# A change to a kernel

A Trainium2 kernel in Tile for eight cores. Each change is traced through the code before it is run; then its result is given, and at the end why.

## The inputs

From the reference program:

~~~python
kernel_name = 'mk_flamingo_gated_d1_seqx_r8_c80437'
~~~

The reference program's inputs, by name, type and shape, before any split over the cores:

~~~text
x: bfloat16 [4, 256, 128]
ctx_1024: bfloat16 [4, 512, 128]
g_xattn: bfloat16 [1]
g_ffn: bfloat16 [1]
L0_xattn_Wq: bfloat16 [1024, 128]
L0_xattn_bq: bfloat16 [1024]
L0_xattn_Wk: bfloat16 [1024, 128]
L0_xattn_bk: bfloat16 [1024]
L0_xattn_Wv: bfloat16 [1024, 128]
L0_xattn_bv: bfloat16 [1024]
L0_xattn_Wo: bfloat16 [128, 1024]
L0_xattn_bo: bfloat16 [128]
L0_ffn_router_w: bfloat16 [8, 128]
L0_ffn_w_gate: bfloat16 [8, 128, 256]
L0_ffn_w_up: bfloat16 [8, 128, 256]
L0_ffn_w_down: bfloat16 [8, 256, 128]
L0_ffn_sw_gate: bfloat16 [128, 256]
L0_ffn_sw_up: bfloat16 [128, 256]
L0_ffn_sw_down: bfloat16 [256, 128]
L0_ffn_gate_w: bfloat16 [1, 128]
~~~

## The kernel

This version passes the check below.

~~~python
import concourse.bass as bass
import concourse.tile as tile
from concourse import mybir
from concourse.masks import make_identity
F32 = mybir.dt.float32
F16 = mybir.dt.float16
BF16 = mybir.dt.bfloat16
ALU = mybir.AluOpType
ACTF = mybir.ActivationFunctionType
def input_shard_spec():
    return {
        "x": (("core_a", "core_b"), "hbm", None),
        "ctx_1024": (("core_a", "core_b"), None, None),
    }
def kernel(tc, ins, outs):
    nc = tc.nc
    out = outs[0]
    with (
        tc.sbuf_pool(name="w", bufs=1) as wp,
        tc.sbuf_pool(name="s", bufs=2) as sp,
        tc.psum_pool(name="psS", bufs=2) as pps,
        tc.psum_pool(name="psG", bufs=4) as ppg,
        tc.manual_schedule(engines={mybir.EngineType.PE, mybir.EngineType.DVE, mybir.EngineType.Activation}),
    ):
        def gbank(dt=F32, name="g"):
            return ppg.tile([128, 512], dt, name=name, tag="g")
        x_sb = wp.tile([128, 128], BF16, name="x_sb")
        cT = wp.tile([128, 4, 128], BF16, name="cT")
        wq = wp.tile([128, 4, 2, 128], BF16, name="wq")
        wk = wp.tile([128, 4, 2, 128], BF16, name="wk")
        wvT = wp.tile([128, 1024], BF16, name="wvT")
        woT = wp.tile([128, 8, 128], BF16, name="woT")
        bqd = wp.tile([128, 8], BF16, name="bqd")
        bvT = wp.tile([128, 8], BF16, name="bvT")
        bo_c = wp.tile([128, 1], BF16, name="bo_c")
        rwT = wp.tile([128, 9], BF16, name="rwT")
        gg = wp.tile([128, 2], BF16, name="gg")
        wg = wp.tile([128, 9, 256], BF16, name="wg")
        wu = wp.tile([128, 9, 256], BF16, name="wu")
        wd = wp.tile([128, 9, 2, 128], BF16, name="wd")
        def load_qk(eng, dst, n, k):
            src = ins[n].rearrange("(j p r) e -> p j (r e)", j=4, r=2)[64 * k:64 * k + 64]
            eng.dma_start(out=dst[64 * k:64 * k + 64].rearrange("p j r e -> p j (r e)"), in_=src)
        nc.gpsimd.dma_start(out=bqd[:].rearrange("p (j r) -> p j r", r=2),
                            in_=ins["L0_xattn_bq"].rearrange("(j p r) -> p j r", j=4, r=2))
        nc.sync.dma_start(out=x_sb[:], in_=ins["x"][0])
        load_qk(nc.scalar, wk, "L0_xattn_Wk", 0)
        load_qk(nc.sync, wq, "L0_xattn_Wq", 0)
        nc.scalar.preload_act_table_set("natural_log_exp_and_others")
        nc.sync.dma_start_transpose(out=cT[:].rearrange("e c k -> e (c k)"), in_=ins["ctx_1024"][0])
        load_qk(nc.sync, wk, "L0_xattn_Wk", 1)
        load_qk(nc.sync, wq, "L0_xattn_Wq", 1)
        nc.sync.dma_start_transpose(out=wvT[:], in_=ins["L0_xattn_Wv"][:, :])
        nc.sync.dma_start_transpose(out=woT[:], in_=ins["L0_xattn_Wo"][:, :])
        nc.sync.dma_start(out=wg[:, 0:8, :], in_=ins["L0_ffn_w_gate"].rearrange("e d f -> d e f"))
        nc.sync.dma_start(out=wg[:, 8, :], in_=ins["L0_ffn_sw_gate"][:, :])
        nc.sync.dma_start(out=wu[:, 0:8, :], in_=ins["L0_ffn_w_up"].rearrange("e d f -> d e f"))
        nc.sync.dma_start(out=wu[:, 8, :], in_=ins["L0_ffn_sw_up"][:, :])
        nc.sync.dma_start(out=wd[:, 0:8], in_=ins["L0_ffn_w_down"].rearrange("e (p t) d -> p e t d", t=2))
        nc.sync.dma_start(out=wd[:, 8], in_=ins["L0_ffn_sw_down"].rearrange("(p t) d -> p t d", t=2))
        zz = wp.tile([128, 512], BF16, name="zz")
        nc.vector.memset(zz[:], 0.0)
        eps = wp.tile([128, 1], F32, name="eps")
        nc.vector.memset(eps[:], 1e-5)
        ident = wp.tile([128, 128], BF16, name="ident")
        make_identity(nc, ident[:])
        ident16 = wp.tile([128, 128], F16, name="ident16")
        nc.gpsimd.tensor_copy(ident16[:], ident[:])
        gmask = wp.tile([128, 4], BF16, name="gmask")
        nc.gpsimd.memset(gmask[:], 1.0)
        nc.gpsimd.affine_select(out=gmask[:], in_=gmask[:], compare_op=ALU.is_ge, fill=0.0, base=0,
                                pattern=[[-32, 4]], channel_multiplier=1)
        nc.gpsimd.affine_select(out=gmask[:], in_=gmask[:], compare_op=ALU.is_ge, fill=0.0, base=31,
                                pattern=[[32, 4]], channel_multiplier=-1)
        for i, g in ((0, "g_xattn"), (1, "g_ffn")):
            nc.gpsimd.dma_start(out=gg[:, i:i + 1], in_=ins[g][:].unsqueeze(0).to_broadcast([128, 1]))
        nc.gpsimd.dma_start(out=bvT[:], in_=ins["L0_xattn_bv"].rearrange("(b p) -> p b", p=128))
        nc.gpsimd.dma_start(out=bo_c[:], in_=ins["L0_xattn_bo"][:].unsqueeze(1))
        nc.gpsimd.dma_start(out=rwT[:, 0:8], in_=ins["L0_ffn_router_w"].rearrange("e d -> d e"))
        nc.gpsimd.dma_start(out=rwT[:, 8:9], in_=ins["L0_ffn_gate_w"].rearrange("e d -> d e"))
        vaug = wp.tile([128, 4, 16, 65], BF16, name="vaug")
        nc.gpsimd.memset(vaug[:, :, :, 64:65], 1.0)
        def warm(n, width=512):
            pw = pps.tile([128, 2, 512], F32, name="pwarm", tag="S")
            for _ in range(n):
                nc.tensor.matmul(pw[:, 0, 0:width], lhsT=zz[:, 0:128], rhs=zz[:, 0:width], start=True, stop=True)
        warm(7)
        def layernorm(dst, src, name):
            st = sp.tile([128, 6], F32, name=f"st{name}")
            mv = sp.tile([128, 2], F32, name=f"mv{name}")
            rs = sp.tile([128, 1], F32, name=f"rs{name}")
            nc.vector.bn_stats(st[:], src)
            nc.vector.bn_aggr(mv[:], st[:])
            nc.scalar.activation(rs[:], mv[:, 1:2], ACTF.Ln, bias=eps[:])
            nc.scalar.activation(rs[:], rs[:], ACTF.Exp, scale=-0.5)
            nc.vector.tensor_scalar(dst, src, mv[:, 0:1], rs[:], ALU.subtract, ALU.mult)
        xn = wp.tile([128, 128], F16, name="xn")
        layernorm(xn[:], x_sb[:], "1")
        xnT = wp.tile([128, 128], F16, name="xnT")
        pt = gbank(F16, "pt")
        nc.tensor.transpose(pt[:, 0:128], xn[:], ident16[:])
        nc.vector.tensor_copy(xnT[:], pt[:, 0:128])
        m_sb = wp.tile([128, 4, 4, 128], F16, name="m_sb")
        def mmat(k):
            pms = [gbank(F32, f"pm{a}") for a in range(2)]
            for j in range(4):
                for r in range(2):
                    for a in range(2):
                        sl = slice(64 * k + 32 * a, 64 * k + 32 * a + 32)
                        nc.tensor.matmul(pms[a][:, j * 128:(j + 1) * 128], lhsT=wq[sl, j, r, :],
                                         rhs=wk[sl, j, r, :], start=(r == 0), stop=(r == 1))
            nc.scalar.copy(m_sb[:, 2 * k].rearrange("p a b -> p (a b)"), pms[0][:])
            nc.vector.tensor_copy(m_sb[:, 2 * k + 1].rearrange("p a b -> p (a b)"), pms[1][:])
        bqz = wp.tile([128, 4, 8], BF16, name="bqz")
        btil = wp.tile([128, 4, 4], F32, name="btil")
        def bias_q(k):
            sl = slice(64 * k, 64 * k + 64)
            pbt = gbank(F32, "pbt")
            for j in range(4):
                for r in range(2):
                    nc.tensor.matmul(pbt[:, 2 * j:2 * j + 2], lhsT=wk[sl, j, r, :],
                                     rhs=bqz[sl, 2 * k:2 * k + 2, 2 * j + r], start=(r == 0), stop=(r == 1))
            nc.vector.tensor_copy(btil[:, :, 2 * k:2 * k + 2], pbt[:, 0:8].rearrange("p (j a) -> p j a", a=2))
        def vproj(k, c, eng):
            pv = gbank(F32, "pv")
            nc.tensor.matmul(pv[:], lhsT=cT[:, c, :], rhs=wvT[:].rearrange("e (j b) -> e j b", j=4)[:, :, 128 * k:128 * k + 128],
                             start=True, stop=True)
            eng(vaug[:, c].rearrange("p (j a) d -> p j a d", a=4)[:, :, 2 * k:2 * k + 2, 0:64],
                pv[:].rearrange("p (j a d) -> p j a d", j=4, a=2))
        qt = wp.tile([128, 4, 4, 128], F16, name="qt")
        o_sb = wp.tile([128, 4, 2, 128], F16, name="o_sb")
        oT = wp.tile([128, 4, 2, 128], F16, name="oT")
        rinv = wp.tile([128, 16], F32, name="rinv")
        P = [wp.tile([128, 4, 512], BF16, name=f"P{g}") for g in range(4)]
        def qtil(g):
            k, u = g // 2, g % 2
            pq = gbank(F32, "pq")
            for i in range(4):
                nc.tensor.matmul(pq[:, i * 128:(i + 1) * 128], lhsT=m_sb[:, 2 * k + i % 2, 2 * u + i // 2, :],
                                 rhs=xnT[:], start=True, stop=True)
            nc.vector.tensor_tensor(
                out=qt[:, g].rearrange("p (j a) q -> p j a q", a=2),
                in0=pq[:].rearrange("p (j a q) -> p j a q", j=2, a=2),
                in1=btil[:, 2 * u:2 * u + 2, 2 * k:2 * k + 2].unsqueeze(3).to_broadcast([128, 2, 2, 128]), op=ALU.add)
        def scores(g, ch):
            ps = pps.tile([128, 2, 512], F32, name="ps", tag="S")
            for cc in range(2):
                nc.tensor.matmul(ps[:, cc, :], lhsT=cT[:, 2 * ch + cc, :], rhs=qt[:, g].rearrange("p j q -> p (j q)"),
                                 start=True, stop=True)
            nc.scalar.activation(P[g][:, 2 * ch:2 * ch + 2, :], ps[:], ACTF.Exp, scale=0.125)
        def av(g):
            k, u = g // 2, g % 2
            po = gbank(F32, "po")
            pov = po[:, 0:260].rearrange("p (i d) -> p i d", i=4)
            for i in range(4):
                h = (2 * u + i // 2) * 4 + 2 * k + i % 2
                for c in range(4):
                    nc.tensor.matmul(pov[:, i, :], lhsT=P[g][:, c, i * 128:(i + 1) * 128], rhs=vaug[:, c, h, :],
                                     start=(c == 0), stop=(c == 3))
            rs = rinv[:, g * 4:g * 4 + 4]
            nc.vector.reciprocal(rs, pov[:, :, 64])
            nc.vector.tensor_tensor(out=o_sb[:, 2 * u:2 * u + 2, k, :].rearrange("p j (a d) -> p j a d", a=2),
                                    in0=pov[:, :, 0:64].rearrange("p (j a) d -> p j a d", a=2),
                                    in1=rs.rearrange("p (j a) -> p j a", a=2).unsqueeze(3).to_broadcast([128, 2, 2, 64]),
                                    op=ALU.mult)
        def o_T(g):
            k, u = g // 2, g % 2
            pw = gbank(F16, "pw")
            for j in range(2):
                nc.tensor.transpose(pw[:, j * 128:(j + 1) * 128], o_sb[:, 2 * u + j, k, :], ident16[:])
            nc.vector.tensor_copy(oT[:, 2 * u:2 * u + 2, k, :], pw[:, 0:256].rearrange("p (j b) -> p j b", j=2))
        x1 = wp.tile([128, 128], F32, name="x1")
        tg = wp.tile([128, 3], F32, name="tg")
        vc, sc = nc.vector.tensor_copy, nc.scalar.copy
        mmat(0)
        nc.vector.tensor_tensor(out=bqz[:], in0=bqd[:].unsqueeze(1).to_broadcast([128, 4, 8]),
                                in1=gmask[:].unsqueeze(2).to_broadcast([128, 4, 8]), op=ALU.mult)
        bias_q(0)
        warm(2)
        qtil(0)
        qtil(1)
        mmat(1)
        scores(0, 0)
        scores(0, 1)
        bias_q(1)
        qtil(2)
        vproj(0, 0, vc)
        vproj(0, 1, sc)
        scores(1, 0)
        vproj(0, 2, vc)
        vproj(0, 3, vc)
        scores(1, 1)
        qtil(3)
        scores(2, 0)
        av(0)
        vproj(1, 0, vc)
        scores(2, 1)
        o_T(0)
        av(1)
        vproj(1, 1, sc)
        vproj(1, 2, vc)
        scores(3, 0)
        o_T(1)
        vproj(1, 3, vc)
        scores(3, 1)
        pcv = gbank(F32, "pcv")
        for b in range(8):
            nc.tensor.matmul(pcv[:, 0:1], lhsT=woT[:, b, :], rhs=bvT[:, b:b + 1], start=(b == 0), stop=(b == 7))
        cvec = wp.tile([128, 1], F16, name="cvec")
        nc.vector.tensor_tensor(out=cvec[:], in0=pcv[:, 0:1], in1=bo_c[:], op=ALU.add)
        nc.scalar.activation(tg[:, 0:2], gg[:], ACTF.Exp, scale=2.0)
        nc.vector.tensor_scalar_add(tg[:, 0:2], tg[:, 0:2], 1.0)
        nc.vector.reciprocal(tg[:, 0:2], tg[:, 0:2])
        nc.vector.tensor_scalar(tg[:, 0:2], tg[:, 0:2], -2.0, 1.0, ALU.mult, ALU.add)
        nc.vector.tensor_scalar(tg[:, 2:3], tg[:, 1:2], 0.5, None, ALU.mult)
        av(2)
        o_T(2)
        pao = gbank(F32, "pao")
        nc.tensor.matmul(pao[:, 0:128], lhsT=cvec[:].to_broadcast([128, 128]), rhs=ident16[:], start=True, stop=False)
        def oproj(g):
            k, u = g // 2, g % 2
            for j in (2 * u, 2 * u + 1):
                nc.tensor.matmul(pao[:, 0:128], lhsT=oT[:, j, k, :], rhs=woT[:, 2 * j + k, :],
                                 start=False, stop=(g == 3 and j == 3))
        oproj(0)
        oproj(1)
        av(3)
        oproj(2)
        o_T(3)
        oproj(3)
        nc.vector.scalar_tensor_tensor(x1[:], pao[:, 0:128], tg[:, 0:1], x_sb[:], ALU.mult, ALU.add)
        tc.no_sync_barrier()
        xn2 = wp.tile([128, 128], F16, name="xn2")
        layernorm(xn2[:], x1[:], "2")
        warm(7)
        xn2T = wp.tile([128, 128], F16, name="xn2T")
        pt2 = gbank(F16, "pt2")
        nc.tensor.transpose(pt2[:, 0:128], xn2[:], ident16[:])
        nc.vector.tensor_copy(xn2T[:], pt2[:, 0:128])
        pl = gbank(F32, "pl")
        nc.tensor.matmul(pl[:, 0:9], lhsT=xn2T[:], rhs=rwT[:], start=True, stop=True)
        pairs = [(0, 1), (2, 3), (4, 5), (6, 7), (8,)]
        pgu, s_sb, h_sb, py = {}, {}, {}, {}
        def gate_up(k):
            if k == 2:
                pgu[k] = [gbank(F32, "pgg"), gbank(F32, "pgu")]
            else:
                pp = pps.tile([128, 2, 512], F32, name="pg", tag="S")
                pgu[k] = [pp[:, 0], pp[:, 1]]
            for gu, w in ((0, wg), (1, wu)):
                for i, e in enumerate(pairs[k]):
                    wv_ = w[:, e, :].rearrange("p (f t) -> p t f", t=2)
                    for t in range(2):
                        o = (i * 2 + t) * 128
                        nc.tensor.matmul(pgu[k][gu][:, o:o + 128], lhsT=wv_[:, t, :], rhs=xn2T[:], start=True, stop=True)
        def silu(k):
            n = len(pairs[k]) * 256
            s_sb[k] = wp.tile([128, 512], BF16, name=f"s_sb{k}")
            nc.scalar.activation(s_sb[k][:, 0:n], pgu[k][0][:, 0:n], ACTF.Silu)
        def glu(k):
            n = len(pairs[k]) * 256
            h_sb[k] = wp.tile([128, 512], BF16, name=f"h_sb{k}")
            nc.vector.tensor_tensor(out=h_sb[k][:, 0:n], in0=pgu[k][1][:, 0:n], in1=s_sb[k][:, 0:n], op=ALU.mult)
        def down(k):
            if k % 2 == 0:
                py["t"] = gbank(F32, "py")
            for i, e in enumerate(pairs[k]):
                o2 = (k % 2) * 256 + i * 128
                py[e] = py["t"][:, o2:o2 + 128]
                for t in range(2):
                    o = (i * 2 + t) * 128
                    nc.tensor.matmul(py[e], lhsT=h_sb[k][:, o:o + 128], rhs=wd[:, e, t, :], start=(t == 0), stop=(t == 1))
        gate_up(0)
        gate_up(1)
        gate_up(2)
        m8 = wp.tile([128, 8], F32, name="m8")
        nc.vector.max(m8[:], pl[:, 0:8])
        dl = wp.tile([128, 8], F32, name="dl")
        nc.vector.tensor_scalar(dl[:], pl[:, 0:8], m8[:, 0:1], None, ALU.subtract)
        keep = wp.tile([128, 8], F32, name="keep")
        nc.vector.tensor_scalar(keep[:], pl[:, 0:8], m8[:, 1:2], None, ALU.is_ge)
        th = wp.tile([128, 9], F32, name="th")
        nc.scalar.activation(th[:, 8:9], pl[:, 8:9], ACTF.Tanh, scale=0.5)
        silu(0)
        nc.scalar.activation(th[:, 0:8], dl[:], ACTF.Tanh, scale=0.5)
        silu(1)
        silu(2)
        glu(0)
        down(0)
        gate_up(3)
        den = wp.tile([128, 8], F32, name="den")
        nc.vector.tensor_scalar(den[:], th[:, 0:8], -1.0, 1.0, ALU.mult, ALU.add)
        rden = wp.tile([128, 8], F32, name="rden")
        nc.vector.reciprocal(rden[:], den[:])
        glu(1)
        down(1)
        gate_up(4)
        silu(3)
        silu(4)
        ee = wp.tile([128, 8], F32, name="ee")
        ssum = wp.tile([128, 1], F32, name="ssum")
        nc.vector.scalar_tensor_tensor(ee[:], th[:, 0:8], 1.0, rden[:], ALU.add, ALU.mult, accum_out=ssum[:])
        cw = wp.tile([128, 9], F32, name="cw")
        nc.vector.tensor_scalar(cw[:, 8:9], th[:, 8:9], tg[:, 2:3], tg[:, 2:3], ALU.mult, ALU.add)
        nc.vector.reciprocal(ssum[:], ssum[:])
        ek = wp.tile([128, 8], F32, name="ek")
        nc.vector.tensor_tensor(out=ek[:], in0=ee[:], in1=keep[:], op=ALU.mult)
        nc.vector.tensor_scalar(cw[:, 0:8], ek[:], ssum[:], tg[:, 1:2], ALU.mult, ALU.mult)
        def act_y(e):
            ys = wp.tile([128, 128], F32, name=f"ys{e}")
            nc.scalar.activation(ys[:], py[e], ACTF.Copy, scale=cw[:, e:e + 1])
            return ys
        def pool_add(a, b, name):
            r = wp.tile([128, 128], F32, name=name)
            nc.gpsimd.tensor_tensor(out=r[:], in0=a[:], in1=b[:], op=ALU.add)
            return r
        def dve_y(e, acc, dt=F32):
            r = wp.tile([128, 128], dt, name=f"acc{e}")
            nc.vector.scalar_tensor_tensor(r[:], py[e], cw[:, e:e + 1], acc[:], ALU.mult, ALU.add)
            return r
        glu(2)
        down(2)
        pa = act_y(0)
        pa = pool_add(pa, act_y(1), "pa1")
        pa = pool_add(pa, act_y(2), "pa2")
        pa = pool_add(pa, act_y(3), "pa3")
        glu(3)
        down(3)
        glu(4)
        down(4)
        acc = dve_y(4, x1)
        acc = dve_y(5, acc)
        acc = dve_y(6, acc)
        acc = dve_y(7, acc)
        accp = wp.tile([128, 128], F32, name="accp")
        nc.vector.tensor_tensor(out=accp[:], in0=acc[:], in1=pa[:], op=ALU.add)
        res = dve_y(8, accp, BF16)
        every = wp.tile([128, 8, 128], BF16, name="every")
        with tc.collective(replica_groups=[list(range(8))], shared_outs=[every[:]], sems=1) as cc:
            (recv,) = cc.sems
            cc.remote_dma_broadcast_einops(every[:], res[:], remote_sem=recv, repeat="R p f -> S p R f")
            cc.wait_inc(recv, 16, acquire=[every[:]])
        nc.sync.dma_start(out=out.rearrange("a (s p) e -> p (a s) e", p=128), in_=every[:])
~~~

## The check

Each version is built for the chip and then run in the instruction-level simulator with its race detector on. The run must end, and the outputs must be finite and agree with the reference within bounds. A version can fail by a data race, a semaphore race, a deadlock, NaN or inf, wrong values, a read of memory that it has not written, or a refusal by the build. The simulator fills memory that was never written with NaN and refuses most reads of bytes that still belong to an earlier tile. Tile gives a tile its slot at its first write; tiles of one tag take their slots in the order in which the code first writes them, while other ready work may be reordered; a deadlock over slots is found when the kernel is built.

## Change 1, to the kernel above

~~~diff
--- before.py
+++ after.py
@@ -41,8 +41,6 @@
         def load_qk(eng, dst, n, k):
             src = ins[n].rearrange("(j p r) e -> p j (r e)", j=4, r=2)[64 * k:64 * k + 64]
             eng.dma_start(out=dst[64 * k:64 * k + 64].rearrange("p j r e -> p j (r e)"), in_=src)
-        nc.gpsimd.dma_start(out=bqd[:].rearrange("p (j r) -> p j r", r=2),
-                            in_=ins["L0_xattn_bq"].rearrange("(j p r) -> p j r", j=4, r=2))
         nc.sync.dma_start(out=x_sb[:], in_=ins["x"][0])
         load_qk(nc.scalar, wk, "L0_xattn_Wk", 0)
         load_qk(nc.sync, wq, "L0_xattn_Wq", 0)
@@ -72,6 +70,8 @@
                                 pattern=[[-32, 4]], channel_multiplier=1)
         nc.gpsimd.affine_select(out=gmask[:], in_=gmask[:], compare_op=ALU.is_ge, fill=0.0, base=31,
                                 pattern=[[32, 4]], channel_multiplier=-1)
+        nc.gpsimd.dma_start(out=bqd[:].rearrange("p (j r) -> p j r", r=2),
+                            in_=ins["L0_xattn_bq"].rearrange("(j p r) -> p j r", j=4, r=2))
         for i, g in ((0, "g_xattn"), (1, "g_ffn")):
             nc.gpsimd.dma_start(out=gg[:, i:i + 1], in_=ins[g][:].unsqueeze(0).to_broadcast([128, 1]))
         nc.gpsimd.dma_start(out=bvT[:], in_=ins["L0_xattn_bv"].rearrange("(b p) -> p b", p=128))
@@ -109,8 +109,11 @@
                         sl = slice(64 * k + 32 * a, 64 * k + 32 * a + 32)
                         nc.tensor.matmul(pms[a][:, j * 128:(j + 1) * 128], lhsT=wq[sl, j, r, :],
                                          rhs=wk[sl, j, r, :], start=(r == 0), stop=(r == 1))
-            nc.scalar.copy(m_sb[:, 2 * k].rearrange("p a b -> p (a b)"), pms[0][:])
-            nc.vector.tensor_copy(m_sb[:, 2 * k + 1].rearrange("p a b -> p (a b)"), pms[1][:])
+            return pms
+        def m_evac(k, pms, u=None):
+            js = slice(0, 4) if u is None else slice(2 * u, 2 * u + 2)
+            for a, eng in ((0, nc.scalar.copy), (1, nc.vector.tensor_copy)):
+                eng(m_sb[:, 2 * k + a, js], pms[a][:].rearrange("p (j b) -> p j b", j=4)[:, js])
         bqz = wp.tile([128, 4, 8], BF16, name="bqz")
         btil = wp.tile([128, 4, 4], F32, name="btil")
         def bias_q(k):
@@ -148,15 +151,20 @@
                 nc.tensor.matmul(ps[:, cc, :], lhsT=cT[:, 2 * ch + cc, :], rhs=qt[:, g].rearrange("p j q -> p (j q)"),
                                  start=True, stop=True)
             nc.scalar.activation(P[g][:, 2 * ch:2 * ch + 2, :], ps[:], ACTF.Exp, scale=0.125)
-        def av(g):
+        avp = {}
+        def av(g, cs=(0, 1, 2, 3)):
             k, u = g // 2, g % 2
-            po = gbank(F32, "po")
+            if 0 in cs:
+                avp[g] = gbank(F32, "po")
+            po = avp[g]
             pov = po[:, 0:260].rearrange("p (i d) -> p i d", i=4)
-            for i in range(4):
-                h = (2 * u + i // 2) * 4 + 2 * k + i % 2
-                for c in range(4):
+            for c in cs:
+                for i in range(4):
+                    h = (2 * u + i // 2) * 4 + 2 * k + i % 2
                     nc.tensor.matmul(pov[:, i, :], lhsT=P[g][:, c, i * 128:(i + 1) * 128], rhs=vaug[:, c, h, :],
                                      start=(c == 0), stop=(c == 3))
+            if 3 not in cs:
+                return
             rs = rinv[:, g * 4:g * 4 + 4]
             nc.vector.reciprocal(rs, pov[:, :, 64])
             nc.vector.tensor_tensor(out=o_sb[:, 2 * u:2 * u + 2, k, :].rearrange("p j (a d) -> p j a d", a=2),
@@ -172,14 +180,22 @@
         x1 = wp.tile([128, 128], F32, name="x1")
         tg = wp.tile([128, 3], F32, name="tg")
         vc, sc = nc.vector.tensor_copy, nc.scalar.copy
-        mmat(0)
+        pm0 = mmat(0)
+        warm(1)
         nc.vector.tensor_tensor(out=bqz[:], in0=bqd[:].unsqueeze(1).to_broadcast([128, 4, 8]),
                                 in1=gmask[:].unsqueeze(2).to_broadcast([128, 4, 8]), op=ALU.mult)
+        m_evac(0, pm0, 0)
         bias_q(0)
-        warm(2)
         qtil(0)
+        m_evac(0, pm0, 1)
         qtil(1)
-        mmat(1)
+        pm1 = mmat(1)
+        m_evac(1, pm1)
+        nc.scalar.activation(tg[:, 0:2], gg[:], ACTF.Exp, scale=2.0)
+        nc.vector.tensor_scalar_add(tg[:, 0:2], tg[:, 0:2], 1.0)
+        nc.vector.reciprocal(tg[:, 0:2], tg[:, 0:2])
+        nc.vector.tensor_scalar(tg[:, 0:2], tg[:, 0:2], -2.0, 1.0, ALU.mult, ALU.add)
+        nc.vector.tensor_scalar(tg[:, 2:3], tg[:, 1:2], 0.5, None, ALU.mult)
         scores(0, 0)
         scores(0, 1)
         bias_q(1)
@@ -208,11 +224,6 @@
             nc.tensor.matmul(pcv[:, 0:1], lhsT=woT[:, b, :], rhs=bvT[:, b:b + 1], start=(b == 0), stop=(b == 7))
         cvec = wp.tile([128, 1], F16, name="cvec")
         nc.vector.tensor_tensor(out=cvec[:], in0=pcv[:, 0:1], in1=bo_c[:], op=ALU.add)
-        nc.scalar.activation(tg[:, 0:2], gg[:], ACTF.Exp, scale=2.0)
-        nc.vector.tensor_scalar_add(tg[:, 0:2], tg[:, 0:2], 1.0)
-        nc.vector.reciprocal(tg[:, 0:2], tg[:, 0:2])
-        nc.vector.tensor_scalar(tg[:, 0:2], tg[:, 0:2], -2.0, 1.0, ALU.mult, ALU.add)
-        nc.vector.tensor_scalar(tg[:, 2:3], tg[:, 1:2], 0.5, None, ALU.mult)
         av(2)
         o_T(2)
         pao = gbank(F32, "pao")
@@ -224,14 +235,16 @@
                                  start=False, stop=(g == 3 and j == 3))
         oproj(0)
         oproj(1)
-        av(3)
+        av(3, (0, 1))
         oproj(2)
+        av(3, (2, 3))
         o_T(3)
         oproj(3)
         nc.vector.scalar_tensor_tensor(x1[:], pao[:, 0:128], tg[:, 0:1], x_sb[:], ALU.mult, ALU.add)
         tc.no_sync_barrier()
         xn2 = wp.tile([128, 128], F16, name="xn2")
         layernorm(xn2[:], x1[:], "2")
+        nc.scalar.preload_act_table_set("silu_and_others")
         warm(7)
         xn2T = wp.tile([128, 128], F16, name="xn2T")
         pt2 = gbank(F16, "pt2")
@@ -323,21 +336,26 @@
         pa = act_y(0)
         pa = pool_add(pa, act_y(1), "pa1")
         pa = pool_add(pa, act_y(2), "pa2")
-        pa = pool_add(pa, act_y(3), "pa3")
         glu(3)
         down(3)
+        acc = dve_y(3, x1)
         glu(4)
         down(4)
-        acc = dve_y(4, x1)
-        acc = dve_y(5, acc)
-        acc = dve_y(6, acc)
+        pa = pool_add(pa, act_y(5), "pa5")
+        pb = act_y(6)
+        acc = dve_y(4, acc)
+        accp = wp.tile([128, 128], F32, name="accp")
+        nc.vector.tensor_tensor(out=accp[:], in0=pb[:], in1=pa[:], op=ALU.add)
         acc = dve_y(7, acc)
-        accp = wp.tile([128, 128], F32, name="accp")
-        nc.vector.tensor_tensor(out=accp[:], in0=acc[:], in1=pa[:], op=ALU.add)
+        accq = wp.tile([128, 128], F32, name="accq")
+        nc.vector.tensor_tensor(out=accq[:], in0=acc[:], in1=accp[:], op=ALU.add)
+        accp = accq
         res = dve_y(8, accp, BF16)
-        every = wp.tile([128, 8, 128], BF16, name="every")
+        every = wp.tile([64, 8, 2, 128], BF16, name="every")
         with tc.collective(replica_groups=[list(range(8))], shared_outs=[every[:]], sems=1) as cc:
             (recv,) = cc.sems
-            cc.remote_dma_broadcast_einops(every[:], res[:], remote_sem=recv, repeat="R p f -> S p R f")
+            cc.remote_dma_broadcast_einops(every[:], res[:].rearrange("(p t) f -> p t f", t=2), remote_sem=recv,
+                                           repeat="R p t f -> S p R t f")
             cc.wait_inc(recv, 16, acquire=[every[:]])
-        nc.sync.dma_start(out=out.rearrange("a (s p) e -> p (a s) e", p=128), in_=every[:])
+        nc.sync.dma_start(out=out.rearrange("a (s p t) e -> p (a s) (t e)", p=64, t=2),
+                          in_=every[:].rearrange("p r t f -> p r (t f)"))
~~~

### Trace

**Step 1. The hunks in order.**
- The `bqd` load moves later on the gpsimd queue, after the `gmask` selects.
- `mmat` now returns its two "g" banks. `m_evac(k, pms, u)` copies them to `m_sb`, whole or by halves of j.
- `av(g, cs)` keeps its bank in `avp[g]`, swaps the loops to c outer and i inner, and can stop before c=3. It touches one "g" bank, columns 0–259.
- The main sequence has `warm(1)` after `mmat(0)`, split evacuations, and the `tg` chain moved up.
- `av(3)` is split around `oproj(2)`.
- An activation-table preload of `silu_and_others` follows the second layernorm.
- - The tail re-divides the nine expert terms over ScalarE, GpSimd and VectorE, with new tiles `accq`, `acc3`, `pa5`, `ys5` and `ys6`.
- `every` becomes [64, 8, 2, 128]. `res` is sent as `(p t) f -> p t f`, and the final store is re-indexed.

**Step 2. The moved `bqd` load.** Is it still written before it is read? The only reader is the `bqz` product, later in the code. Its `in0=bqd[:]` is a tracked tile read, so it waits for the DMA. The write stays ahead in program order.

**Step 3. `m_evac` halves.** With u=0, `js` is 0:2. `qtil(0)` has k=0, u=0 and reads `m_sb[:, i % 2, i // 2]`, that is j 0 and 1 of both a. These are exactly the bytes that `m_evac(0, pm0, 0)` wrote. `qtil(1)` reads j 2 and 3, written by `m_evac(0, pm0, 1)` just before it. The k=1 call copies all four j. Each source is a PSUM fp32 view [128, 2 or 4, 128] and each destination has the same shape in fp16 SBUF, so ScalarE and VectorE may both run it.

**Step 4. "g" slots at the start.** Can four buffers deadlock while `pm0` is held longer? First writes run `pt`, `pm0`, `pm1`, `pbt`, which fill four slots. `qtil(0)`'s `pq` takes `pt`'s slot, free after the `xnT` copy. `qtil(1)`'s `pq` can take the slot of `pm0`, whose last read is in `m_evac(0, pm0, 1)`, issued before it. The DVE order is evacuate half, `btil`, `qt` 0, evacuate half, `qt` 1, and no entry waits on a later one. `mmat(1)` then takes slots already drained. No cycle forms.

**Step 5. The `tg` chain.** Its ScalarE `Exp` reads `gg`, filled by two gpsimd DMAs that precede it in the code. `tg` is next read at `x1` and in `cw`, both later. The Exp set is already loaded. This is only a placement change.

**Step 6. `av` with the loops swapped.** Four groups i=0..3 share one bank: `pov = po[:, 0:260]`, 65 fp32 columns each, all 128 partitions. Every group opens with `start=(c == 0)`. Can four groups stay open in one bank?

The Trainium skill, in the PSUM page, states that a first-flag matmul clears the written bits of the whole 2 KiB bank over the quadrants it writes, not only its own columns. A later matmul without the flag overwrites where the bit is clear and adds where it is set.

By hand for `av(0)`, cs = (0,1,2,3):
- c=0, i=0: clears the bank, writes columns 0–64, sets their bits.
- c=0, i=1: clears the bank again, so bits 0–64 are gone; writes 65–129.
- c=0, i=2: clears again; writes 130–194.
- c=0, i=3: clears again; writes 195–259. Only these bits stay set.
- c=1, i=0: no flag, bits 0–64 clear, so it overwrites. The c=0 partial sum is lost.
- c=1, i=1 and i=2: the same loss.
- c=1, i=3: bits set, so it adds correctly.
- c=2 and c=3: all bits are now set and all groups add.

At the end i=3 holds four chunks, while i=0, 1 and 2 hold chunks 1–3 only. Before the change i was outer, so each group finished before the next start cleared its bits.

**Step 7. Does the normaliser hide it?** Column 64 of each group is the sum of weights through `vaug[..., 64:65]` = 1.0, and it loses c=0 too. The quotient is therefore a finite softmax over keys 128–511 instead of 0–511. No NaN arises, but three of four heads in every `av` call ignore a quarter of the context: 12 of 16 heads. That feeds `o_sb`, `oproj`, `x1` and the router, where a top-2 choice can also flip.

**Step 8. `av(3)` split.** `oproj(2)` runs between the halves but writes `pao`, another bank, so it does not touch these bits. The loss already occurs in the first half. `avp[3]` is read last after c=3, so its slot stays held. `pcv`, `pao` and the short-lived `pw` tiles fit beside it.

**Step 9. The preload.** Ln and Exp of the second layernorm precede it; Tanh and Silu follow. Whether the named set holds both is not listed in the Trainium skill, so nothing is rested on it.

**Step 10. Tail coverage.** `pa` = 0+1+2+5, `pb` = 6, `acc` = x1+3+4+7, and 8 comes last. All nine experts and `x1` enter once. `act_y(5)` reads the tile written by `down(2)`, and `pb` reads expert 6 from `down(3)`; both are issued earlier. Slots run `pt2`, `pl`, `pgg`, `pgu`, then three `py` tiles reusing `pt2`, `pl` and `pgg`, each with its readers already issued. GpSimd's adds touch SBUF only. `down` finishes each group before the next start, so its bank is sound.

**Step 11. The collective.** Token 2p+t of rank R goes to `every[p, R, t]`, and the store `a (s p t) e` returns it to s·128+2p+t; the shapes agree. The source view of `res` steps one partition in its second dimension. The DMA page of the Trainium skill says such a pattern mis-addresses when it reaches the DGE as is. Whether the einops helper splits it into separate descriptors is not printed, so this remains a second, open risk.

**Step 12. Weighing.** The fault of step 6 occurs on every schedule, since PE order is fixed. The likeliest outcome is finite outputs outside the bounds. The doubts are whether the gated attention term is small enough to slip under the bounds, and whether the builder objects to the split-partition source.

Verdict before the run: it gives wrong values (chance of passing: 12 in 100).

### Result

The version was refused by the build.

~~~text
AssertionError: an SBUF operand that walks partition rows in a dim other than its first is built with AP.rearrange_multi_partition, not passed as a plain AP: AP(tensor=Tile(name='acc8_615', shape=VecI64([128, 128]), dtype=dt.bfloat16, base_partition=0, manual_sbuf_range=None, manual_base_name=None, donated_from=None), offset=0, ap=[[256, 64], [128, 2], [1, 128]], const_val=None, runtime_checks=(), dep_tracking_offset=None)
~~~

## Trying a fix

Step 11 left this risk open: `acc8_615`, [128, 128] bfloat16, is `res`, and [256, 64], [128, 2], [1, 128] is its `(p t) f` view, so the source needs the named builder. Step 6's cleared partial sums are mended too: only c=0, i=0 may start the shared bank.

~~~diff
--- before.py
+++ after.py
@@ -163,5 +163,5 @@
                     h = (2 * u + i // 2) * 4 + 2 * k + i % 2
                     nc.tensor.matmul(pov[:, i, :], lhsT=P[g][:, c, i * 128:(i + 1) * 128], rhs=vaug[:, c, h, :],
-                                     start=(c == 0), stop=(c == 3))
+                                     start=(c == 0 and i == 0), stop=(c == 3))
             if 3 not in cs:
                 return
@@ -355,5 +355,5 @@
         with tc.collective(replica_groups=[list(range(8))], shared_outs=[every[:]], sems=1) as cc:
             (recv,) = cc.sems
-            cc.remote_dma_broadcast_einops(every[:], res[:].rearrange("(p t) f -> p t f", t=2), remote_sem=recv,
+            cc.remote_dma_broadcast_einops(every[:], res[:].rearrange_multi_partition("(p t) f -> p t f", t=2), remote_sem=recv,
                                            repeat="R p t f -> S p R t f")
             cc.wait_inc(recv, 16, acquire=[every[:]])
~~~

The builder that the message names declares the second partition dimension openly, and the destination and store keep their layout. In `av`, the first matmul clears all 512 columns' bits; the next three c=0 matmuls overwrite clear bits, and the twelve later ones add. The main risk is that `rearrange_multi_partition` takes other arguments or that the broadcast refuses its result; a smaller one is a fault behind the build refusal. Chance of passing: 76 in 100.

The patched version stopped with an error in the simulator.

~~~text
concourse.bass_interp.WorkerFailure: Worker process crashed during simulation: 1 (exit code 1), 2 (exit code 1), 3 (exit code 1), 4 (exit code 1), 5 (exit code 1), 6 (exit code 1), 7 (exit code 1), 8 (exit code 1)
Worker 1 raised RuntimeError: I-335: start=False matmul into po_321 outside an open accumulation group in that PSUM bank (none started, already stopped, or the data belongs to another group): missing start=True?
(The other workers' errors are in this exception's `raised`, and on stderr.)
~~~

### A second try, on top of the first

The build refusal is gone; the new message shows that the first patch fell short in `av`. `po_321` is a bank of `av`. The patched loop starts once, on 65 columns for c=0, i=0, and then sets `stop=(c == 3)` for each i. So i=1 at c=0 goes without a start to columns that the starting matmul did not name, and after i=0 stops at c=3, three more start=False matmuls follow in the bank. The message does not say which place it met; "already stopped" fits the matmuls after the stop. Change 1 interleaved the four groups. The repair has to give one group over all 260 columns, opened before and closed after the sixteen matmuls. Zero products from `zz` do that and keep c outer and the split `av(3)`; restoring i as outer would not support that split.

~~~diff
--- before.py
+++ after.py
@@ -157,4 +157,5 @@
             if 0 in cs:
                 avp[g] = gbank(F32, "po")
+                nc.tensor.matmul(avp[g][:, 0:260], lhsT=zz[:, 0:128], rhs=zz[:, 0:260], start=True, stop=False)
             po = avp[g]
             pov = po[:, 0:260].rearrange("p (i d) -> p i d", i=4)
@@ -163,7 +164,8 @@
                     h = (2 * u + i // 2) * 4 + 2 * k + i % 2
                     nc.tensor.matmul(pov[:, i, :], lhsT=P[g][:, c, i * 128:(i + 1) * 128], rhs=vaug[:, c, h, :],
-                                     start=(c == 0 and i == 0), stop=(c == 3))
+                                     start=False, stop=False)
             if 3 not in cs:
                 return
+            nc.tensor.matmul(po[:, 0:260], lhsT=zz[:, 0:128], rhs=zz[:, 0:260], start=False, stop=True)
             rs = rinv[:, g * 4:g * 4 + 4]
             nc.vector.reciprocal(rs, pov[:, :, 64])
~~~

The opening product writes zeros and sets the bits of columns 0 to 259, sixteen matmuls add, and a zero product over the same columns closes the group before VectorE reads. `pao` already stays open while another bank is written, so the split `av(3)` is no new case. No slot is added. What remains is whether the simulator accepts narrower additions within a wider group, and a later fault in the tail or broadcast that this error hid. Chance of passing: 84 in 100.

The patched version passed the check.

The run confirms both parts together: the named builder's view gives right values, and `av` passes as one group. The patched version was not run on a chip. The patch cures the fault and keeps the split. It adds eight zero matmuls, two for each g. "The repair has to give one group over all 260 columns" is stronger than the message shows: by the PSUM page one start at c=0, i=0 gives the right sums on the chip. "only c=0, i=0 may start" is false: the `zz` product starts.

## Why change 1 failed

The rule that decides the refusal is the message's own: an SBUF operand may walk partition rows only in its first dim, unless it is built with the named method. The DMA page gives the ground: the partition comes from dim 0, and later steps stay inside that partition's row. Before the change, plain `res[:]` had its partitions in dim 0 alone.

The first try met a second rule, the simulator's, as the message puts it for these matmuls: a start=False matmul must fall in an accumulation group that is open in its bank. The message fits a matmul after an early stop; the second try removes that stop. With i outer, each group ended before the next began. By the PSUM page a stop has no observable effect on hardware, and a matmul without a start overwrites where the bits are clear. So what the first try left in `av` is a fault for the checker alone, and the zero products of the second try only satisfy the simulator there. The repeated start of the failing version loses sums on the chip's rules too.

On a chip. The build refuses this version, so no program exists and nothing reaches a chip.

On a chip. The build refuses this version, so no program exists and nothing reaches a chip.

The trace in hindsight. Step 11 stopped short. It saw that the source view "steps one partition in its second dimension" and cited the page against it, then left it as "a second, open risk". A plain `rearrange` that splits dim 0 of an SBUF tile was already printed and already broke the dim-0 rule. The page says that such a pattern builds and mis-addresses, so it does not foretell a refusal. The builder's check and its method's name appear in the message alone.

Step 6 is sound by the PSUM page, but no run had its repeated starts together with an operand that builds. Its wrong values were therefore never seen. The first try started only on 65 columns, kept `stop=(c == 3)` for each i and was stopped by the simulator. The patched version opens and closes each bank once and passes.

Step 12's forecast of wrong values was false: it named the builder's objection as a doubt and put a later fault ahead of the build.

To carry over. When a change rearranges an SBUF tile that feeds a broadcast, write out the access pattern's steps: a dim after the first that steps a whole row walks partitions and needs the multi-partition form. Where the build refuses, no wrong value is ever seen, so settle the operand's form before weighing values. When groups that share a PSUM bank are interleaved, check the stops as well as the starts.
